# A change to a kernel

A Trainium2 kernel in Tile for eight cores. Each change is traced through the code before it is run; then its result is given, and at the end why.

## The inputs

From the reference program:

~~~python
kernel_name = 'mk_sandwich_d1_jaxref_r8_e3bcec'
~~~

The reference program's inputs, by name, type and shape, before any split over the cores:

~~~text
L0_attn_x: bfloat16 [8, 1024, 128]
L0_attn_W_in: bfloat16 [512, 128]
L0_attn_conv_w: bfloat16 [256, 4]
L0_attn_conv_b: bfloat16 [256]
L0_attn_W_x: bfloat16 [96, 256]
L0_attn_W_dt: bfloat16 [256, 64]
L0_attn_b_dt: bfloat16 [256]
L0_attn_A_log: bfloat16 [256, 16]
L0_attn_Dp: bfloat16 [256]
L0_attn_W_out: bfloat16 [128, 256]
L0_ffn_Wqkv: bfloat16 [384, 128]
L0_ffn_bqkv: bfloat16 [384]
L0_ffn_Wo: bfloat16 [128, 128]
L0_ffn_bo: bfloat16 [128]
L0_ffn_g1: bfloat16 [128]
L0_ffn_be1: bfloat16 [128]
L0_ffn_g2: bfloat16 [128]
L0_ffn_be2: bfloat16 [128]
L0_ffn_Wg: bfloat16 [8, 128]
L0_ffn_W1: bfloat16 [8, 128, 512]
L0_ffn_b1: bfloat16 [8, 512]
L0_ffn_W2: bfloat16 [8, 512, 128]
L0_ffn_b2: bfloat16 [8, 128]
~~~

## The kernel

This version passes the check below.

~~~python
from contextlib import ExitStack
import numpy as np
import concourse.bass as bass
import concourse.tile as tile
from concourse import mybir
F32 = mybir.dt.float32
F16 = mybir.dt.float16
BF16 = mybir.dt.bfloat16
I16 = mybir.dt.int16
ALU = mybir.AluOpType
AF = mybir.ActivationFunctionType
AX = mybir.AxisListType
PSUM = bass.MemoryType.PSUM
GROUP = [list(range(8))]
EPS = 1e-5
TS = [2, 2, 2, 2]
OFF = [0, 2, 4, 6]
NLOC = 4
BIG = 1e30
YLAG = 2
XWAIT = 5
EA = 8
def input_shard_spec():
    return {"L0_attn_x": (("core_a", "core_b", "hbm"), None, None)}
def bc(ap, dim, n):
    shape = list(ap.shape)
    shape.insert(dim, n)
    return ap.unsqueeze(dim).broadcast_to(shape)
def kernel(tc, ins, outs):
    nc = tc.nc
    out = outs[0]
    I = {k.replace("L0_attn_", "a_").replace("L0_ffn_", "f_"): v for k, v in ins.items()}
    V, S_, G, TE, SY = nc.vector, nc.scalar, nc.gpsimd, nc.tensor, nc.sync
    eye = np.eye(128, dtype=np.float32)
    bfn = mybir.dt.np(BF16)
    m32 = np.where((np.arange(32)[:, None] % 4) == (np.arange(32)[None, :] % 4), 0.0, -BIG)
    neg = np.zeros((16, 8, 4, 128), np.float32)
    for e in range(8):
        neg[e, e] = -BIG
    wts = np.tile(np.arange(8, 0, -1, dtype=np.float32)[None, :], (128, 1))
    cnp = np.concatenate([
        eye.astype(np.float16).view(np.int16),
        eye.astype(bfn).view(np.int16),
        np.tile(m32, (4, 1)).astype(bfn).view(np.int16),
        wts.astype(np.float16).view(np.int16),
    ], axis=1)
    const_d = nc.inline_tensor(np.ascontiguousarray(cnp), name="constpack")
    neg_d = nc.inline_tensor(np.ascontiguousarray(neg.astype(bfn)), name="negpack")
    NCON = cnp.shape[1]
    bcd = [nc.dram_tensor(f"bc_bounce{k}", [32, 128 * T], F16) for k, T in enumerate(TS)]
    TM = max(TS)
    zdd = [nc.dram_tensor(f"diag_bounce{q}", [128, 4, TM, 128], F16) for q in range(4)]
    evd = [nc.dram_tensor(f"gather{k}", [8, 128, T * 128], BF16) for k, T in enumerate(TS)]
    with ExitStack() as es:
        cst = es.enter_context(tc.tile_pool(name="cst", bufs=1))
        sp = es.enter_context(tc.tile_pool(name="sp", bufs=4))
        tl = es.enter_context(tc.tile_pool(name="tl", bufs=1))
        pst = es.enter_context(tc.tile_pool(name="pst", bufs=2, space=PSUM))
        psb = es.enter_context(tc.tile_pool(name="psb", bufs=2, space=PSUM))
        psy = es.enter_context(tc.tile_pool(name="psy", bufs=1, space=PSUM))
        psm = es.enter_context(tc.tile_pool(name="psm", bufs=3, space=PSUM))
        es.enter_context(nc.allow_non_contiguous_dma(reason="small and diagonal transfers"))
        def PT(shape, dt=F32):
            return pst.tile(shape, dt, name="pt", tag="pt")
        def PB(shape, dt=F32):
            return psb.tile(shape, dt, name="pb", tag="pb")
        def PM(shape, dt=F32):
            return psm.tile(shape, dt, name="pm", tag="pm")
        ET = mybir.EngineType
        es.enter_context(tc.manual_schedule(engines={ET.PE, ET.Activation, ET.DVE, ET.Pool, ET.SP}))
        xs = cst.tile([128, 8, 128], BF16, name="xs")
        def load_x(k):
            T = TS[k]
            SY.dma_start(xs[:, OFF[k]:OFF[k] + T, :], I["a_x"][0, 128 * OFF[k]:128 * (OFF[k] + T), :].rearrange("(p t) c -> p t c", t=T))
        load_x(0)
        cw = cst.tile([128, 2, 4], BF16, name="cw")
        S_.dma_start(cw[:], I["a_conv_w"].rearrange("(j p) k -> p j k", p=128))
        win = cst.tile([128, 4, 128], BF16, name="win")
        for w in range(2):
            S_.dma_start(win[:, 2 * w:2 * w + 2, :], I["a_W_in"][256 * w:256 * w + 256, :].rearrange("(j p) c -> p j c", p=128))
        con = cst.tile([128, NCON], I16, name="con")
        SY.dma_start(con[:], const_d[:, :])
        ident = con[:, 0:128].bitcast(F16)
        identb = con[:, 128:256].bitcast(BF16)
        mask32 = con[:, 256:288].bitcast(BF16)
        wts8 = con[:, 288:296].bitcast(F16)
        alog = cst.tile([128, 2, 16], BF16, name="alog")
        SY.dma_start(alog[:], I["a_A_log"].rearrange("(j p) n -> p j n", p=128))
        vrowa = cst.tile([4, 128], BF16, name="vrowa")
        vrowb = cst.tile([7, 128], BF16, name="vrowb")
        S_.dma_start(vrowa[0:2, :], I["a_conv_b"].rearrange("(j p) -> j p", p=128))
        S_.dma_start(vrowa[2:4, :], I["a_b_dt"].rearrange("(j p) -> j p", p=128))
        for k in range(1, len(TS)):
            load_x(k)
        wx = cst.tile([96, 256], BF16, name="wx")
        SY.dma_start(wx[:], I["a_W_x"][:, :])
        wdt = cst.tile([128, 2, 64], BF16, name="wdt")
        SY.dma_start(wdt[:], I["a_W_dt"].rearrange("(j p) r -> p j r", p=128))
        zt = cst.tile([128, 4 * TM * 128], F16, name="zt", tag="dgb0", bufs=2)
        G.memset(zt[:].bitcast(F32), 0.0)
        for q in (1, 2, 3, 0):
            SY.dma_start(zdd[q].rearrange("p a b c -> p (a b c)"), zt[:])
        for r0, nm, n in ((0, "a_Dp", 2), (2, "f_bqkv", 3), (5, "f_g1", 1), (6, "f_be1", 1)):
            SY.dma_start(vrowb[r0:r0 + n, :], I[nm].rearrange("(j p) -> j p", p=128))
        wout = cst.tile([128, 256], BF16, name="wout")
        wqkv = cst.tile([128, 3, 128], BF16, name="wqkv")
        wo = cst.tile([128, 128], BF16, name="wo")
        borow = cst.tile([1, 128], BF16, name="borow")
        wg = cst.tile([8, 128], BF16, name="wg")
        b2 = cst.tile([128, 128], BF16, name="b2")
        mb = cst.tile([128, 8, 4, 128], BF16, name="mb")
        gb2 = cst.tile([128, 2, 128], BF16, name="gb2")
        w1 = cst.tile([128, 8, 512], BF16, name="w1")
        w2 = cst.tile([128, 8, 4, 128], BF16, name="w2")
        nmTs = [cst.tile([128, 128 * TM], BF16, name=f"nmT{i}") for i in range(3)]
        def late_loads():
            SY.dma_start(wout[:], I["a_W_out"][:, :])
            SY.dma_start(wqkv[:], I["f_Wqkv"].rearrange("(j p) c -> p j c", p=128))
            SY.dma_start(wo[:], I["f_Wo"][:, :])
            SY.dma_start(borow[:], I["f_bo"][:].unsqueeze(0))
            SY.dma_start(wg[:], I["f_Wg"][:, :])
        def expert_loads():
            SY.dma_start(b2[8:16, :], I["f_b2"][:, :])
            SY.dma_start(mb[0:16, :, :, :], neg_d[:, :, :, :])
            for e in range(8):
                SY.dma_start(mb[8 + e:9 + e, e, :, :].rearrange("p f c -> p (f c)"), I["f_b1"][e:e + 1, :])
            SY.dma_start(w1[:], I["f_W1"].rearrange("e c f -> c e f"))
            SY.dma_start(w2[:], I["f_W2"].rearrange("e (t f) c -> f e t c", f=128))
            for k, nm in enumerate(["f_g2", "f_be2"]):
                SY.dma_start(gb2[:, k, :], I[nm][:].unsqueeze(0).broadcast_to([128, 128]))
        onesr = cst.tile([1, 128], BF16, name="onesr")
        V.memset(onesr[:], 1.0)
        zrow = cst.tile([1, 512], BF16, name="zrow")
        V.memset(zrow[:], 0.0)
        mhalf = cst.tile([128, 8], F32, name="mhalf")
        V.memset(mhalf[:], -0.5)
        aneg = cst.tile([128, 2, 16], F32, name="aneg")
        S_.activation(aneg[:], alog[:], AF.Exp)
        warm = cst.tile([128, 1], F32, name="warm")
        S_.activation(warm[:], aneg[:, 0, 0:1], AF.Silu)
        junk = cst.tile([128, 128], F16, name="junk")
        def rstd_a(dst, src, scale=1.0):
            V.tensor_scalar(dst, src, scale, EPS, ALU.mult, ALU.add)
            G.tensor_tensor(dst, dst, mhalf[:, :src.shape[-1]], ALU.pow)
        rstd = rstd_a
        mhalf = cst.tile([128, 8], F32, name="mhalf")
        V.memset(mhalf[:], -0.5)
        warm = cst.tile([128, 1], F32, name="warm")
        S_.activation(warm[:], mhalf[:, 0:1], AF.Silu)
        junk = cst.tile([128, 128], F16, name="junk")
        def rstd(dst, src, scale=1.0):
            n = src.shape[-1]
            V.tensor_scalar(dst, src, scale, EPS, ALU.mult, ALU.add)
            G.tensor_tensor(dst, dst, mhalf[:, :n], ALU.pow)
        st0 = cst.tile([128, 8, 6], F32, name="st0")
        mv0 = cst.tile([128, 8, 2], F32, name="mv0")
        rs0 = cst.tile([128, 8], F32, name="rs0")
        x0 = [sp.tile([128, T, 128], F16, name=f"x0{k}", tag="a", bufs=12) for k, T in enumerate(TS)]
        x0T = cst.tile([128, 1032], F16, name="x0T")
        V.memset(x0T[:, 0:8], 0.0)
        nmean = cst.tile([128, 8], F32, name="nmean")
        def ln_stats(lo, hi):
            for t in range(lo, hi):
                V.bn_stats(st0[:, t, :], xs[:, t, :])
            for t in range(lo, hi):
                V.bn_aggr(mv0[:, t, :], st0[:, t, :])
            rstd(rs0[:, lo:hi], mv0[:, lo:hi, 1])
        def ln_apply(k):
            for t in range(OFF[k], OFF[k] + TS[k]):
                V.tensor_scalar(x0[k][:, t - OFF[k], :], xs[:, t, :], mv0[:, t, 0:1], rs0[:, t:t + 1], ALU.subtract, ALU.mult)
        def x_transpose(k):
            T = TS[k]
            b0 = 128 * OFF[k]
            pT = PT([128, 512], F16)
            for t in range(T):
                TE.transpose(pT[:, t * 128:(t + 1) * 128], x0[k][:, t, :], ident)
            V.tensor_copy(x0T[:, 8 + b0:8 + b0 + 128 * T].rearrange("c (p t) -> c t p", t=T),
                          pT[:, 0:128 * T].rearrange("c (t p) -> c t p", t=T))
        T0 = TS[0]
        NCH = len(TS)
        wkT = cst.tile([128, 2, 4, 128], F16, name="wkT")
        wzT = cst.tile([128, 2, 128], F16, name="wzT")
        wxT = cst.tile([128, 2, 32], F16, name="wxT")
        wdelT = cst.tile([128, 2, 256], F16, name="wdelT")
        cw32 = cst.tile([128, 2, 4], F32, name="cw32")
        wsc = [sp.tile([128, 4, 128], F16, name="wsc", tag="a", bufs=12) for _ in range(2)]
        vec = cst.tile([128, 11], F32, name="vec")
        xc16 = cst.tile([128, 2, 1024], F16, name="xc16")
        zs16 = cst.tile([128, 2, 1024], F16, name="zs16")
        delta = cst.tile([128, 2, 1024], F32, name="delta")
        uT = cst.tile([128, 8, 256], F16, name="uT")
        bT = cst.tile([128, T0, NLOC], F32, name="bT")
        bc16 = [cst.tile([32, 128 * T], F16, name=f"bc16_{k}") for k, T in enumerate(TS)]
        cbc, dgb = {}, {}
        def conv_proj(c0, L):
            for j in range(2):
                pm = PM([128, 512])
                for q in range(4):
                    o = 8 + c0 - 3 + q
                    TE.matmul(pm[:, :L], wkT[:, j, q, :], x0T[:, o:o + L], start=(q == 0), stop=(q == 3))
                S_.activation(xc16[:, j, c0:c0 + L], pm[:, :L], AF.Silu, bias=vec[:, j:j + 1])
        def bc_proj(k):
            T = TS[k]
            c0, L = 128 * OFF[k], 128 * T
            pm = PT([32, 512])
            for j in range(2):
                TE.matmul(pm[:, :L], wxT[:, j, :], xc16[:, j, c0:c0 + L], start=(j == 0), stop=(j == 1))
            V.tensor_copy(bc16[k][:], pm[:, :L])
            SY.dma_start(bcd[k][:, :], bc16[k][:])
        def bc_spread(k, quarters):
            T = TS[k]
            L = 128 * T
            for q in quarters:
                cbc[k, q] = cst.tile([128, 4, 128 * TM], F16, name=f"cbc{k}", tag=f"cbc{q}", bufs=2)
                if (k, q) not in dgb:
                    dgb[k, q] = cst.tile([128, 4, TM, 128], F16, name=f"dgb{k}", tag=f"dgb{q}", bufs=2)
                if not (k == 0 and 4 * q < NLOC):
                    zv = bass.AP(zdd[q], 0, [[T * 128, 4], [128, T], [4 * TM * 128 + 1, 128], [1, 1]])
                    SY.dma_start(zv, bc16[k][4 * q:4 * q + 4, :].rearrange("n (b p) -> n b p", p=128).unsqueeze(3))
                SY.dma_start(cbc[k, q][:, :, :L], bcd[k][16 + 4 * q:20 + 4 * q, :].unsqueeze(0).broadcast_to([128, 4, L]))
                if not (k == 0 and 4 * q < NLOC):
                    SY.dma_start(dgb[k, q][:, :, 0:T, :].rearrange("p n b c -> p n (b c)"),
                                 zdd[q].rearrange("p a b c -> p (a b c)")[:, 0:4 * L].rearrange("p (n f) -> p n f", n=4))
        def b_local():
            pb = PT([128, T0, NLOC])
            for t in range(T0):
                for j in range(2):
                    TE.matmul(pb[:, t, :], xc16[:, j, t * 128:(t + 1) * 128], wxT[:, j, 0:NLOC], start=(j == 0), stop=(j == 1))
            V.tensor_copy(bT[:], pb[:])
            dgb[0, 0] = cst.tile([128, 4, TM, 128], F16, name="dgb0", tag="dgb0", bufs=2)
            for n in range(NLOC):
                for t in range(T0):
                    V.tensor_scalar(dgb[0, 0][:, n, t, :], ident, bT[:, t, n:n + 1], None, ALU.mult)
        def z_proj(c0, L):
            for j in range(2):
                pm = (PM, PB)[j]([128, 512])
                TE.matmul(pm[:, :L], wzT[:, j, :], x0T[:, 8 + c0:8 + c0 + L], start=True, stop=True)
                S_.activation(zs16[:, j, c0:c0 + L], pm[:, :L], AF.Silu)
        def delta_proj(c0, L):
            for jo in range(2):
                pm = (PM, PB)[jo]([128, 512])
                for j in range(2):
                    TE.matmul(pm[:, :L], wdelT[:, j, jo * 128:(jo + 1) * 128], xc16[:, j, c0:c0 + L], start=(j == 0), stop=(j == 1))
                S_.activation(delta[:, jo, c0:c0 + L], pm[:, :L], AF.Softplus, bias=vec[:, 2 + jo:3 + jo])
        def u_prep(k):
            T = TS[k]
            c0, L = 128 * OFF[k], 128 * T
            u16 = sp.tile([128, 2, 128 * TM], F16, name="u16", tag="u16", bufs=2)
            V.tensor_tensor(u16[:, :, :L], delta[:, :, c0:c0 + L], xc16[:, :, c0:c0 + L], ALU.mult)
            pu = PT([128, 4, 256], F16)
            for b in range(T):
                for j in range(2):
                    TE.transpose(pu[:, b, j * 128:(j + 1) * 128], u16[:, j, b * 128:(b + 1) * 128], ident)
            V.tensor_copy(uT[:, OFF[k]:OFF[k] + T, :], pu[:, :T, :])
        c1 = 128 * T0
        ln_stats(0, T0)
        V.tensor_copy(cw32[:], cw[:])
        for i in range(8):
            j, k = divmod(i, 4)
            if i % 3 == 2:
                G.tensor_scalar(wsc[j][:, k, :], win[:, j, :], cw32[:, j, k:k + 1], 0.0, ALU.mult, ALU.add)
            else:
                V.tensor_scalar(wsc[j][:, k, :], win[:, j, :], cw32[:, j, k:k + 1], None, ALU.mult)
        ln_apply(0)
        x_transpose(0)
        V.tensor_scalar(aneg[:], aneg[:], -1.0, None, ALU.mult)
        pk = PM([128, 2, 4, 128], F16)
        for j in range(2):
            for k in range(4):
                TE.transpose(pk[:, j, k, :], wsc[j][:, k, :], ident)
            (S_.copy if j == 0 else V.tensor_copy)(wkT[:, j, :, :], pk[:, j, :, :])
        pva = PT([128, 4], BF16)
        TE.transpose(pva[:], vrowa[:], identb[:4, :4])
        S_.copy(vec[:, 0:4], pva[:])
        px = PT([128, 2, 96], BF16)
        for j in range(2):
            TE.transpose(px[:, j, :], wx[:, j * 128:(j + 1) * 128], identb[:96, :96])
        pdt = PT([64, 2, 128], BF16)
        for j in range(2):
            TE.transpose(pdt[:, j, :], wdt[:, j, :], identb)
        wdtT = cst.tile([64, 256], BF16, name="wdtT")
        S_.copy(wxT[:], px[:, :, 64:96])
        S_.copy(wdtT[:], pdt[:].rearrange("r j d -> r (j d)"))
        conv_proj(0, c1)
        pdl = PT([128, 2, 256])
        for j in range(2):
            TE.matmul(pdl[:, j, :], wx[:64, j * 128:(j + 1) * 128], wdtT[:], start=True, stop=True)
        V.tensor_copy(wdelT[:], pdl[:])
        bc_proj(0)
        delta_proj(0, c1)
        b_local()
        bc_spread(0, range(4))
        late_loads()
        ln_stats(T0, 8)
        u_prep(0)
        for k in range(1, NCH):
            ln_apply(k)
        for k in range(1, NCH):
            x_transpose(k)
        pvb = PT([128, 8], BF16)
        TE.transpose(pvb[:, 0:7], vrowb[:], identb[:7, :7])
        V.tensor_copy(vec[:, 4:11], pvb[:, 0:7])
        V.tensor_scalar(nmean[:], mv0[:, :, 0], -1.0, None, ALU.mult)
        ddp = cst.tile([128, 2, 128], BF16, name="ddp")
        for j in range(2):
            G.tensor_scalar(ddp[:, j, :], identb, vec[:, 4 + j:5 + j], 0.0, ALU.mult, ALU.add)
        pz = PT([128, 2, 128], BF16)
        for j in range(2):
            TE.transpose(pz[:, j, :], win[:, 2 + j, :], identb)
        V.tensor_copy(wzT[:], pz[:])
        def late_memsets():
            G.memset(b2[:], 0.0)
            G.memset(mb[:].bitcast(F32), 0.0)
            for i in range(3):
                G.memset(nmTs[i][:].bitcast(F32), 0.0)
        def conv_rest():
            pa = PM([128, 2, c1])
            pl = [PM([128, 512]) for _ in range(2)]
            parts = [(pa[:, j, :], j, c1, 512 - c1) for j in range(2)] + [(pl[j][:], j, 512, 512) for j in range(2)]
            for pm, j, c0, L in parts:
                for q in range(4):
                    o = 8 + c0 - 3 + q
                    TE.matmul(pm[:, :L], wkT[:, j, q, :], x0T[:, o:o + L], start=(q == 0), stop=(q == 3))
                    if q % 2 and L == 512:
                        yield
                if L < 512:
                    yield
            for pm, j, c0, L in parts:
                S_.activation(xc16[:, j, c0:c0 + L], pm[:, :L], AF.Silu, bias=vec[:, j:j + 1])
            for h in range(2):
                for j in range(2):
                    pm = PM([128, 512])
                    TE.matmul(pm[:], wzT[:, j, :], x0T[:, 8 + 512 * h:520 + 512 * h], start=True, stop=True)
                    S_.activation(zs16[:, j, 512 * h:512 * h + 512], pm[:], AF.Silu)
            yield
        def delta_rest():
            pa = PM([128, 2, c1])
            pl = [PM([128, 512]) for _ in range(2)]
            parts = [(pa[:, j, :], j, c1, 512 - c1) for j in range(2)] + [(pl[j][:], j, 512, 512) for j in range(2)]
            for pm, jo, c0, L in parts:
                for j in range(2):
                    TE.matmul(pm[:, :L], wdelT[:, j, jo * 128:(jo + 1) * 128], xc16[:, j, c0:c0 + L], start=(j == 0), stop=(j == 1))
                yield
            for pm, jo, c0, L in parts:
                S_.activation(delta[:, jo, c0:c0 + L], pm[:, :L], AF.Softplus, bias=vec[:, 2 + jo:3 + jo])
            yield
        def bc_rest(k):
            T = TS[k]
            c0, L = 128 * OFF[k], 128 * T
            pm = PT([32, 512])
            for j in range(2):
                TE.matmul(pm[:, :L], wxT[:, j, :], xc16[:, j, c0:c0 + L], start=(j == 0), stop=(j == 1))
            yield
            V.tensor_copy(bc16[k][:], pm[:, :L])
            SY.dma_start(bcd[k][:, :], bc16[k][:])
            yield
        def u_rest(k):
            T = TS[k]
            c0, L = 128 * OFF[k], 128 * T
            u16 = sp.tile([128, 2, 128 * TM], F16, name="u16", tag="u16", bufs=2)
            V.tensor_tensor(u16[:, :, :L], delta[:, :, c0:c0 + L], xc16[:, :, c0:c0 + L], ALU.mult)
            yield
            pu = PT([128, 4, 256], F16)
            for b in range(T):
                for j in range(2):
                    TE.transpose(pu[:, b, j * 128:(j + 1) * 128], u16[:, j, b * 128:(b + 1) * 128], ident)
            yield
            V.tensor_copy(uT[:, OFF[k]:OFF[k] + T, :], pu[:, :T, :])
            yield
        woutT = cst.tile([128, 2, 128], F16, name="woutT")
        wqkvT = cst.tile([128, 3, 128], F16, name="wqkvT")
        woT = cst.tile([128, 128], F16, name="woT")
        wgT = cst.tile([128, 8], F16, name="wgT")
        wsum = cst.tile([128, 3], F32, name="wsum")
        qb = cst.tile([128, 1], F32, name="qb")
        bvc = cst.tile([128, 1], F16, name="bvc")
        bo32 = cst.tile([1, 128], F32, name="bo32")
        bos = cst.tile([1, 1], F32, name="bos")
        bo16 = cst.tile([1, 128], F16, name="bo16")
        ones16 = cst.tile([1, 128], F16, name="ones16")
        def late_weights():
            po = PT([128, 6, 128], BF16)
            for j in range(2):
                TE.transpose(po[:, j, :], wout[:, j * 128:(j + 1) * 128], identb)
            for j in range(3):
                TE.transpose(po[:, 2 + j, :], wqkv[:, j, :], identb)
            TE.transpose(po[:, 5, :], wo[:], identb)
            yield
            V.tensor_reduce(wsum[:, 0:2], po[:, 0:2, :], AX.X, ALU.add)
            V.tensor_reduce(wsum[:, 2:3], po[:, 5, :], AX.X, ALU.add)
            yield
            V.tensor_scalar(wsum[:], wsum[:], -1.0 / 128.0, None, ALU.mult)
            V.tensor_scalar(qb[:], vec[:, 6:7], qsc, None, ALU.mult)
            V.tensor_copy(bvc[:], vec[:, 8:9])
            yield
            for j in range(2):
                S_.activation(woutT[:, j, :], po[:, j, :], AF.Identity, bias=wsum[:, j:j + 1])
            yield
            S_.activation(woT[:], po[:, 5, :], AF.Identity, bias=wsum[:, 2:3])
            S_.activation(wqkvT[:, 0, :], po[:, 2, :], AF.Copy, scale=qsc)
            yield
            S_.copy(wqkvT[:, 1:3, :], po[:, 3:5, :])
            pg = PT([128, 8], BF16)
            TE.transpose(pg[:], wg[:], identb[:8, :8])
            pbo = PT([1, 128])
            TE.matmul(pbo[:], bvc[:], woT[:], start=True, stop=True)
            yield
            S_.copy(wgT[:], pg[:])
            V.tensor_tensor(bo32[:], pbo[:], borow[:], ALU.add)
            yield
            V.tensor_reduce(bos[:], bo32[:], AX.X, ALU.add)
            yield
            V.tensor_scalar(bos[:], bos[:], -1.0 / 128.0, None, ALU.mult)
            yield
            V.tensor_scalar(bo16[:], bo32[:], bos[:, 0:1], None, ALU.add)
            yield
        qsc = float(1.0 / np.sqrt(32.0))
        V.memset(ones16[:], 1.0)
        sb = [cst.tile([128, T, 2, 128], F16, name=f"sb{k}") for k, T in enumerate(TS)]
        rb = [cst.tile([128, T, 2, 128], F16, name=f"rb{k}") for k, T in enumerate(TS)]
        cc = es.enter_context(tc.collective(replica_groups=GROUP, shared_outs=[r[:] for r in rb] + [e[:, :, :] for e in evd], sems=2 * NCH))
        ypt, at, bt, ht, cht = {}, {}, {}, {}, {}
        half = [(k, n, j) for k in range(NCH) for n in range(16) for j in range(2)]
        def geom(k):
            return TS[k], OFF[k], 128 * TS[k], 128 * OFF[k]
        def emit_exp(i):
            k, n, j = half[i]
            T, o0, L, l0 = geom(k)
            a = sp.tile([128, 128 * TM], F32, name="a", tag="a", bufs=12)
            S_.activation(a[:, :L], delta[:, j, l0:l0 + L], AF.Exp, scale=aneg[:, j, n:n + 1])
            at[i] = a
        def emit_b(st):
            k, n, _ = half[2 * st]
            T, o0, L, l0 = geom(k)
            b = psb.tile([128, 2, 256], F32, name="pb", tag="pb")
            for j in range(2):
                for i in range(T):
                    TE.matmul(b[:, j, 128 * i:128 * i + 128], uT[:, o0 + i, j * 128:(j + 1) * 128], dgb[k, n // 4][:, n % 4, i, :], start=True, stop=True)
            bt[st] = b
        def emit_scan(i):
            k, n, j = half[i]
            T, o0, L, l0 = geom(k)
            if j == 0:
                ht[k, n] = sp.tile([128, 2, 128 * TM], F16, name="h", tag="h", bufs=19)
            init = 0.0 if k == 0 else ht[k - 1, n][:, j, 128 * TS[k - 1] - 1:128 * TS[k - 1]]
            V.tensor_tensor_scan(ht[k, n][:, j, :L], at[i][:, :L], bt[i // 2][:, j, :L], init, ALU.mult, ALU.add)
        def emit_ch(st):
            k, n, _ = half[2 * st]
            L = 128 * TS[k]
            ch = sp.tile([128, 2, 128 * TM], F16, name="ch", tag="ch", bufs=4)
            G.tensor_tensor(ch[:, :, :L], ht[k, n][:, :, :L], bc(cbc[k, n // 4][:, n % 4, :L], 1, 2), ALU.mult)
            cht[st] = ch
        def emit_y(st):
            k, n, _ = half[2 * st]
            T, o0, L, l0 = geom(k)
            if n == 0:
                yp = psy.tile([128, 2, 128 * TM], F32, name="yp", tag="yp")
                ypt[k] = yp
                TE.matmul(yp[:, :, :], onesr[:], zrow[:, 0:256 * TM], start=True, stop=False, skip_group_check=True)
                for j in range(2):
                    TE.matmul(yp[:, j, :L], ddp[:, j, :], xc16[:, j, l0:l0 + L], start=False, stop=False, skip_group_check=True)
            for j in range(2):
                TE.matmul(ypt[k][:, j, :L], ident, cht[st][:, j, :L], start=False, stop=(n == 15), skip_group_check=True)
        moe_in = {}
        def chain(k):
            T, o0, L, l0 = geom(k)
            yp = ypt[k]
            PC = PB if scan_done else PT
            yz = tl.tile([128, 2, TM, 128], F16, name="yz", tag="yz")
            for j in range(2):
                V.tensor_tensor(yz[:, j, :T, :].rearrange("d t p -> d p t"), yp[:, j, :L].rearrange("d (p t) -> d p t", t=T),
                                zs16[:, j, l0:l0 + L].rearrange("d (p t) -> d p t", t=T), ALU.mult)
                yield j and "f"
            pout = PC([128, 4, 128])
            for t in range(T):
                for j in range(2):
                    TE.matmul(pout[:, t, :], yz[:, j, t, :], woutT[:, j, :], start=(j == 0), stop=(j == 1))
            yield "f"
            ss = tl.tile([128, 6, 4], F32, name="ss", tag="ss", bufs=2)
            for t in range(T):
                S_.activation(junk[:], pout[:, t, :], AF.Square, accum_out=ss[:, 0, t:t + 1])
            yield
            yield "s"
            rstd_a(ss[:, 1, :T], ss[:, 0, :T], 1.0 / 128.0)
            yield
            yield
            for t in range(T):
                V.scalar_tensor_tensor(sb[k][:, t, 0, :], pout[:, t, :], ss[:, 1, t:t + 1], xs[:, o0 + t, :], ALU.mult, ALU.add)
            yield "f"
            for t in range(T):
                S_.activation(junk[:], sb[k][:, t, 0, :], AF.Square, bias=nmean[:, o0 + t:o0 + t + 1], accum_out=ss[:, 2, t:t + 1])
            yield
            yield "s"
            rstd_a(ss[:, 3, :T], ss[:, 2, :T], 1.0 / 128.0)
            yield
            yield
            for t in range(T):
                V.tensor_scalar(sb[k][:, t, 1, :], sb[k][:, t, 0, :], mv0[:, o0 + t, 0:1], ss[:, 3, t:t + 1], ALU.subtract, ALU.mult)
            inc = cc.remote_dma_broadcast_einops(rb[k][:].rearrange("p t w c -> p (t w c)"), sb[k][:].rearrange("p t w c -> p (t w c)"),
                                                 remote_sem=cc.sems[2 * k], rearrange="R (S g a) f -> S (g R a) f", sizes={"g": 4, "a": 4})
            cc.wait_inc(cc.sems[2 * k], inc, acquire=[rb[k][:]])
            for _ in range(3 if scan_done else XWAIT):
                yield
            r = rb[k]
            pT = PC([128, 512], F16)
            for t in range(T):
                TE.transpose(pT[:, t * 128:(t + 1) * 128], r[:, t, 1, :], ident)
            yield "f"
            x2T = tl.tile([128, 128 * TM], F16, name="x2T", tag="x2T")
            S_.copy(x2T[:, :L], pT[:, :L])
            yield
            pqk, pv = PC([128, 2, 256]), PC([128, TM, 128])
            TE.matmul(pqk[:, 0, :L], wqkvT[:, 0, :], x2T[:, :L], start=True, stop=True)
            TE.matmul(pqk[:, 1, :L], wqkvT[:, 1, :], x2T[:, :L], start=True, stop=True)
            for t in range(T):
                TE.matmul(pv[:, t, :], x2T[:, t * 128:(t + 1) * 128], wqkvT[:, 2, :], start=True, stop=True)
            yield "f"
            qT = tl.tile([128, 128 * TM], F16, name="qT", tag="qT")
            kT = tl.tile([128, 128 * TM], F16, name="kT", tag="kT")
            vv = tl.tile([128, TM, 128], F16, name="vv", tag="vv")
            S_.activation(qT[:, :L], pqk[:, 0, :L], AF.Identity, bias=qb[:, 0:1])
            S_.activation(kT[:, :L], pqk[:, 1, :L], AF.Identity, bias=vec[:, 7:8])
            yield "f"
            S_.copy(vv[:, :T, :], pv[:, :T, :])
            yield "s"
            mx = tl.tile([128, 4, TM], F32, name="mx", tag="mx")
            sm = tl.tile([128, 4, TM], F32, name="sm", tag="sm")
            Sx = tl.tile([128, 4, TM, 32], F32, name="Sx", tag="Sx")
            E16 = tl.tile([128, 4, TM, 32], F16, name="E16", tag="E16")
            P16 = tl.tile([128, 4, TM, 32], F16, name="P16", tag="P16")
            PTr = tl.tile([128, 4, TM, 32], F16, name="PTr", tag="PTr")
            def scores(h):
                Sp = PC([128, 4, 32])
                TE.matmul(Sp[:, :T, :], identb, bc(mask32, 1, T), start=True, stop=False, skip_group_check=True)
                for t in range(T):
                    for g in range(4):
                        c0 = t * 128 + 32 * g
                        TE.matmul(Sp[32 * g:32 * g + 32, t, :], qT[32 * h:32 * h + 32, c0:c0 + 32], kT[32 * h:32 * h + 32, c0:c0 + 32],
                                  start=False, stop=True, tile_position=(32 * h, 32 * g), skip_group_check=True)
                return Sp
            for h in (0, 2):
                S2 = [scores(h), scores(h + 1)]
                yield
                yield "s"
                for i in range(2):
                    V.tensor_reduce(mx[:, h + i, :T], S2[i][:, :T, :], AX.X, ALU.max)
                for i in range(2):
                    V.tensor_tensor(Sx[:, h + i, :T, :], S2[i][:, :T, :], bc(mx[:, h + i, :T], 2, 32), ALU.subtract)
                yield "f"
            S_.activation(E16[:, :, :T, :], Sx[:, :, :T, :], AF.Exp)
            yield
            yield "s"
            V.tensor_reduce(sm[:, :, :T], E16[:, :, :T, :], AX.X, ALU.add)
            V.reciprocal(sm[:, :, :T], sm[:, :, :T])
            yield "f"
            V.tensor_tensor(P16[:, :, :T, :], E16[:, :, :T, :], bc(sm[:, :, :T], 3, 32), ALU.mult)
            V.transpose(PTr[:, :, :T, :], P16[:, :, :T, :])
            yield "f"
            oT = tl.tile([128, TM, 4, 32], F16, name="oT", tag="oT")
            def pv_out(g):
                O = PC([128, 4, 32])
                for t in range(T):
                    for h in range(4):
                        TE.matmul(O[32 * h:32 * h + 32, t, :], vv[32 * g:32 * g + 32, t, 32 * h:32 * h + 32], PTr[32 * g:32 * g + 32, h, t, :],
                                  start=True, stop=True, tile_position=(32 * g, 32 * h), skip_group_check=True)
                return O
            for g in (0, 2):
                O2 = [pv_out(g), pv_out(g + 1)]
                yield "f"
                for i in range(2):
                    S_.copy(oT[:, :T, g + i, :], O2[i][:, :T, :])
                yield
            py = PC([128, 4, 128])
            for t in range(T):
                TE.matmul(py[:, t, :], oT[:, t, :, :], woT[:], start=True, stop=False)
                TE.matmul(py[:, t, :], ones16[:], bo16[:], start=False, stop=False)
                TE.matmul(py[:, t, :], x2T[:, t * 128:(t + 1) * 128], ident, start=False, stop=True)
            yield "f"
            for t in range(T):
                S_.activation(junk[:], py[:, t, :], AF.Square, accum_out=ss[:, 4, t:t + 1])
            yield
            yield "s"
            yield "s"
            rstd_a(ss[:, 5, :T], ss[:, 4, :T], 1.0 / 128.0)
            yield
            yield
            yn = tl.tile([128, TM, 128], F16, name="yn", tag="yn")
            for t in range(T):
                S_.activation(yn[:, t, :], py[:, t, :], AF.Copy, scale=ss[:, 5, t:t + 1])
            yield "f"
            pyT = PC([128, 512], F16)
            for t in range(T):
                TE.transpose(pyT[:, t * 128:(t + 1) * 128], yn[:, t, :], ident)
            yield "f"
            yT = tl.tile([128, 128 * TM], F16, name="yT", tag="yT", bufs=3)
            S_.activation(yT[:, :L], pyT[:, :L], AF.Identity, scale=vec[:, 9:10], bias=vec[:, 10:11])
            yield
            lg = PC([128, 4, 8])
            for t in range(T):
                TE.matmul(lg[:, t, :], yT[:, t * 128:(t + 1) * 128], wgT[:], start=True, stop=True)
            yield
            yield "s"
            m1 = tl.tile([128, 4], F32, name="m1", tag="m1")
            mk = tl.tile([128, 4, 8], F32, name="mk", tag="mk")
            mkb = tl.tile([128, 4, 16], BF16, name="mkb", tag="mkb")
            V.tensor_reduce(m1[:, :T], lg[:, :T, :], AX.X, ALU.max)
            V.tensor_tensor(mk[:, :T, :], lg[:, :T, :], bc(m1[:, :T], 2, 8), ALU.is_equal)
            V.tensor_tensor(mk[:, :T, :], mk[:, :T, :], bc(wts8, 1, T), ALU.mult)
            V.tensor_reduce(m1[:, :T], mk[:, :T, :], AX.X, ALU.max)
            V.tensor_tensor(mkb[:, :T, 0:8], mk[:, :T, :], bc(m1[:, :T], 2, 8), ALU.is_lt)
            V.tensor_tensor(mkb[:, :T, 8:16], mk[:, :T, :], bc(m1[:, :T], 2, 8), ALU.is_equal)
            yield "f"
            pmk = PC([16, 512], BF16)
            for t in range(T):
                TE.transpose(pmk[:, t * 128:(t + 1) * 128], mkb[:, t, :], identb)
            yield "f"
            nmT = nmTs[k % 3]
            S_.copy(nmT[0:16, :L], pmk[:, :L])
            moe_in[k] = (yT, nmT)
            yield
        def moe(k, ACC):
            T, o0, L, l0 = geom(k)
            yT, nmT = moe_in[k]
            acc = ACC([128, TM, 128])
            TE.matmul(acc[:, :T, :], onesr[:], zrow[:, :L], start=True, stop=False, skip_group_check=True)
            for t in range(T):
                TE.matmul(acc[:, t, :], yT[:, t * 128:(t + 1) * 128], ident, start=False, stop=False, skip_group_check=True)
                TE.matmul(acc[:, t, :], nmT[:, t * 128:(t + 1) * 128], b2[:], start=False, stop=False, skip_group_check=True)
            yield
            F = 4 // T
            units = [(e, f0) for e in range(8) for f0 in range(0, 4, F)]
            def first(u):
                e, f0 = units[u]
                ph = PM([128, F, L])
                phs[u] = ph
                for f in range(F):
                    TE.matmul(ph[:, f, :], w1[:, e, (f0 + f) * 128:(f0 + f + 1) * 128], yT[:, :L], start=True, stop=False)
                    TE.matmul(ph[:, f, :], mb[:, e, f0 + f, :], nmT[:, :L], start=False, stop=True)
                    yield "f"
            def relu(u, ph):
                h16 = tl.tile([128, 512], F16, name="h16", tag="h16", bufs=4)
                hv = h16[:, :F * L].rearrange("p (f l) -> p f l", f=F)
                if scan_done and u % 2 == 1 and not ends:
                    V.tensor_scalar(hv, ph[:], 0.0, None, ALU.max)
                else:
                    S_.activation(hv, ph[:], AF.Relu)
                return hv
            def second(u, hv):
                e, f0 = units[u]
                for f in range(F):
                    for t in range(T):
                        TE.matmul(acc[:, t, :], hv[:, f, t * 128:(t + 1) * 128], w2[:, e, f0 + f, :], start=False,
                                  stop=(e == 7 and f0 + f == 3), skip_group_check=True)
            phs, hvs = {}, {}
            NU = len(units)
            for u in range(NU + 2):
                if 1 <= u <= NU:
                    hvs[u - 1] = relu(u - 1, phs.pop(u - 1))
                if u < NU:
                    yield from first(u)
                if u >= 2:
                    second(u - 2, hvs.pop(u - 2))
                yield
            yield "matmuls done"
            yield
            st = tl.tile([128, 4, 6], F32, name="st", tag="st")
            mv = tl.tile([128, 4, 2], F32, name="mv", tag="mv")
            rs = tl.tile([128, 4], F32, name="rs", tag="rs")
            w = tl.tile([128, TM, 128], F32, name="w", tag="w")
            z = tl.tile([128, TM, 128], F16, name="z", tag="z")
            def stats(src):
                for t in range(T):
                    V.bn_stats(st[:, t, :], src[:, t, :])
                yield
                for t in range(T):
                    V.bn_aggr(mv[:, t, :], st[:, t, :])
                yield "f"
                rstd_a(rs[:, :T], mv[:, :T, 1])
                yield "f"
            yield from stats(acc)
            for t in range(T):
                V.scalar_tensor_tensor(w[:, t, :], acc[:, t, :], mv[:, t, 0:1], gb2[:, 0, :], ALU.subtract, ALU.mult)
            yield "accumulator free"
            yield "s"
            for t in range(T):
                V.scalar_tensor_tensor(z[:, t, :], w[:, t, :], rs[:, t:t + 1], gb2[:, 1, :], ALU.mult, ALU.add)
            yield
            yield from stats(z)
            for t in range(T):
                V.tensor_scalar(w[:, t, :], z[:, t, :], mv[:, t, 0:1], None, ALU.subtract)
            yield
            yield "s"
            fin = tl.tile([128, TM, 128], BF16, name="fin", tag="fin", bufs=2)
            for t in range(T):
                V.scalar_tensor_tensor(fin[:, t, :], w[:, t, :], rs[:, t:t + 1], rb[k][:, t, 0, :], ALU.mult, ALU.add)
            inc = cc.remote_dma_broadcast_einops(evd[k][:, :, :], fin[:, :T, :].rearrange("p t c -> p (t c)"),
                                                 remote_sem=cc.sems[2 * k + 1], repeat="R p f -> S R p f")
            cc.wait_inc(cc.sems[2 * k + 1], inc, acquire=[evd[k][:, :, :]])
            for _ in range(0 if scan_done else XWAIT):
                yield
            src = bass.AP(evd[k], 0, [[4 * T * 128, 8], [32 * T * 128, 32], [1, 4 * T * 128]])
            SY.dma_start(out[:, l0:l0 + L, :].rearrange("s (b x) c -> s b (x c)", b=32), src)
            yield
        scan_done = False
        def prep():
            yield from conv_rest()
            late_memsets()
            yield from bc_rest(1)
            for q in range(4):
                bc_spread(1, [q])
                yield
            yield from bc_rest(2)
            yield from delta_rest()
            warm_ok.append(1)
            for k in range(1, NCH):
                if k == 3:
                    yield from bc_rest(3)
                yield from u_rest(k)
                if k == 1:
                    yield from late_weights()
        warm_ok = []
        def adv(g):
            r = next(g, "end")
            while r == ("s" if scan_done else "f"):
                r = next(g, "end")
            return r
        def finished(g):
            return adv(g) == "end"
        mq, ends, held = [], [], set()
        def PY(shape, dt=F32):
            return psy.tile(shape, dt, name="yp", tag="yp")
        def step_ends():
            for e in list(ends):
                r = adv(e[0])
                if r == "accumulator free":
                    held.discard(e[1])
                elif r == "end":
                    ends.remove(e)
        def step_moe():
            if mq:
                if mq[0][1] is None:
                    pool = PM if not scan_done else PB if mq[0][0] == NCH - 1 else PY
                    if pool in held or (pool is PM and held):
                        return
                    held.add(pool)
                    mq[0] = (moe(mq[0][0], pool), pool)
                if adv(mq[0][0]) == "matmuls done":
                    ends.append(mq.pop(0))
        def keep_warm():
            pm = PM([128, 512])
            TE.matmul(pm[:], ident, x0T[:, 0:512], start=True, stop=True)
        NH, NS = len(half), len(half) // 2
        for i in range(EA):
            emit_exp(i)
        emit_b(0)
        side = [prep()]
        for i in range(NH):
            k, n, j = half[i]
            st = i // 2
            if i + EA < NH:
                emit_exp(i + EA)
            if j == 0 and st + 1 < NS:
                emit_b(st + 1)
            emit_scan(i)
            if j == 1:
                emit_ch(st)
                if st >= YLAG:
                    emit_y(st - YLAG)
                    kk, nn, _ = half[2 * (st - YLAG)]
                    if nn == 15:
                        side.append((kk, chain(kk)))
                if n % 4 == 3 and 0 < k < NCH - 1:
                    bc_spread(k + 1, [n // 4])
            if i == 12:
                expert_loads()
            for g in list(side):
                if isinstance(g, tuple):
                    if finished(g[1]):
                        side.remove(g)
                        mq.append((g[0], None))
                elif finished(g):
                    side.remove(g)
            step_ends()
            if i % 5 in (0, 2, 4) and i < NH - 5:
                step_moe()
            if j == 0 and not mq and warm_ok:
                keep_warm()
        for st in range(NS - YLAG, NS):
            emit_y(st)
        scan_done = True
        side.append((NCH - 1, chain(NCH - 1)))
        while side or mq or ends:
            r = "f"
            for g in list(side):
                r = adv(g[1])
                if r == "end":
                    side.remove(g)
                    mq.append((g[0], None))
            step_ends()
            step_moe()
            if r is None:
                step_moe()
~~~

## The check

Each version is built for the chip and then run in the instruction-level simulator with its race detector on. The run must end, and the outputs must be finite and agree with the reference within bounds. A version can fail by a data race, a semaphore race, a deadlock, NaN or inf, wrong values, a read of memory that it has not written, or a refusal by the build. The simulator fills memory that was never written with NaN and refuses most reads of bytes that still belong to an earlier tile. Tile gives a tile its slot at its first write; tiles of one tag take their slots in the order in which the code first writes them, while other ready work may be reordered; a deadlock over slots is found when the kernel is built. The race detector takes semaphore waits and drains, with what follows from them, as order. Queue order serves between TensorE's matmuls and transposes, except in the row-tile case below; on another engine it does not order a compute instruction's write after an earlier compute instruction's read, whatever the distance. It also counts as data races, when nothing orders them, two engines on one PSUM bank and 32-partition quadrant, reads included; two matmuls from different row tiles of one tiling mode into one bank and quadrant; and two Pool instructions in which different Q7 cores both read or both write the same 16 partitions, the cores being counted from each operand's start partition. A wait on an engine's compute instruction covers its earlier compute instructions. Most reads of SBUF or PSUM bytes last written under another tensor's name are refused, padding included.

## Change 1, to the kernel above

~~~diff
--- before.py
+++ after.py
@@ -242,7 +242,7 @@
                 for j in range(2):
                     TE.matmul(pm[:, :L], wdelT[:, j, jo * 128:(jo + 1) * 128], xc16[:, j, c0:c0 + L], start=(j == 0), stop=(j == 1))
                 S_.activation(delta[:, jo, c0:c0 + L], pm[:, :L], AF.Softplus, bias=vec[:, 2 + jo:3 + jo])
-        def u_prep(k):
+        def u_prep(k, between):
             T = TS[k]
             c0, L = 128 * OFF[k], 128 * T
             u16 = sp.tile([128, 2, 128 * TM], F16, name="u16", tag="u16", bufs=2)
@@ -251,6 +251,7 @@
             for b in range(T):
                 for j in range(2):
                     TE.transpose(pu[:, b, j * 128:(j + 1) * 128], u16[:, j, b * 128:(b + 1) * 128], ident)
+            between()
             V.tensor_copy(uT[:, OFF[k]:OFF[k] + T, :], pu[:, :T, :])
         c1 = 128 * T0
         ln_stats(0, T0)
@@ -263,12 +264,13 @@
                 V.tensor_scalar(wsc[j][:, k, :], win[:, j, :], cw32[:, j, k:k + 1], None, ALU.mult)
         ln_apply(0)
         x_transpose(0)
+        for j in range(2):
+            pk = PM([128, 4, 128], F16)
+            for k in range(4):
+                TE.transpose(pk[:, k, :], wsc[j][:, k, :], ident)
+            V.tensor_copy(wkT[:, j, :, :], pk[:])
+        ln_stats(T0, 8)
         V.tensor_scalar(aneg[:], aneg[:], -1.0, None, ALU.mult)
-        pk = PM([128, 2, 4, 128], F16)
-        for j in range(2):
-            for k in range(4):
-                TE.transpose(pk[:, j, k, :], wsc[j][:, k, :], ident)
-            (S_.copy if j == 0 else V.tensor_copy)(wkT[:, j, :, :], pk[:, j, :, :])
         pva = PT([128, 4], BF16)
         TE.transpose(pva[:], vrowa[:], identb[:4, :4])
         S_.copy(vec[:, 0:4], pva[:])
@@ -291,23 +293,27 @@
         b_local()
         bc_spread(0, range(4))
         late_loads()
-        ln_stats(T0, 8)
-        u_prep(0)
-        for k in range(1, NCH):
-            ln_apply(k)
-        for k in range(1, NCH):
-            x_transpose(k)
-        pvb = PT([128, 8], BF16)
-        TE.transpose(pvb[:, 0:7], vrowb[:], identb[:7, :7])
-        V.tensor_copy(vec[:, 4:11], pvb[:, 0:7])
-        V.tensor_scalar(nmean[:], mv0[:, :, 0], -1.0, None, ALU.mult)
+        u_prep(0, lambda: [ln_apply(k) for k in range(1, NCH)])
+        def x_rest():
+            yield
+            for k in range(1, NCH):
+                x_transpose(k)
+                yield
+            pvb = PT([128, 8], BF16)
+            TE.transpose(pvb[:, 0:7], vrowb[:], identb[:7, :7])
+            V.tensor_copy(vec[:, 4:11], pvb[:, 0:7])
+            V.tensor_scalar(nmean[:], mv0[:, :, 0], -1.0, None, ALU.mult)
+            for j in range(2):
+                G.tensor_scalar(ddp[:, j, :], identb, vec[:, 4 + j:5 + j], 0.0, ALU.mult, ALU.add)
+            yield
+            pz = PT([128, 2, 128], BF16)
+            for j in range(2):
+                TE.transpose(pz[:, j, :], win[:, 2 + j, :], identb)
+            yield
+            yield
+            V.tensor_copy(wzT[:], pz[:])
+            yield
         ddp = cst.tile([128, 2, 128], BF16, name="ddp")
-        for j in range(2):
-            G.tensor_scalar(ddp[:, j, :], identb, vec[:, 4 + j:5 + j], 0.0, ALU.mult, ALU.add)
-        pz = PT([128, 2, 128], BF16)
-        for j in range(2):
-            TE.transpose(pz[:, j, :], win[:, 2 + j, :], identb)
-        V.tensor_copy(wzT[:], pz[:])
         def late_memsets():
             G.memset(b2[:], 0.0)
             G.memset(mb[:].bitcast(F32), 0.0)
@@ -340,6 +346,8 @@
             for pm, jo, c0, L in parts:
                 for j in range(2):
                     TE.matmul(pm[:, :L], wdelT[:, j, jo * 128:(jo + 1) * 128], xc16[:, j, c0:c0 + L], start=(j == 0), stop=(j == 1))
+                yield
+            while now[0] < 21:
                 yield
             for pm, jo, c0, L in parts:
                 S_.activation(delta[:, jo, c0:c0 + L], pm[:, :L], AF.Softplus, bias=vec[:, 2 + jo:3 + jo])
@@ -703,22 +711,22 @@
             yield
         scan_done = False
         def prep():
+            yield from x_rest()
+            late_memsets()
             yield from conv_rest()
-            late_memsets()
+            side.append(delta_rest())
+            yield
+            yield
             yield from bc_rest(1)
-            for q in range(4):
-                bc_spread(1, [q])
-                yield
-            yield from bc_rest(2)
-            yield from delta_rest()
+            bc_spread(1, range(4))
+            while now[0] < 23:
+                yield
+            for k in range(1, NCH):
+                yield from u_rest(k)
+                if k + 1 < NCH:
+                    yield from bc_rest(k + 1)
             warm_ok.append(1)
-            for k in range(1, NCH):
-                if k == 3:
-                    yield from bc_rest(3)
-                yield from u_rest(k)
-                if k == 1:
-                    yield from late_weights()
-        warm_ok = []
+        warm_ok, now = [], [0]
         def adv(g):
             r = next(g, "end")
             while r == ("s" if scan_done else "f"):
@@ -757,6 +765,7 @@
         for i in range(NH):
             k, n, j = half[i]
             st = i // 2
+            now[0] = i
             if i + EA < NH:
                 emit_exp(i + EA)
             if j == 0 and st + 1 < NS:
@@ -771,7 +780,9 @@
                         side.append((kk, chain(kk)))
                 if n % 4 == 3 and 0 < k < NCH - 1:
                     bc_spread(k + 1, [n // 4])
-            if i == 12:
+            if i == 9:
+                side.append(late_weights())
+            if i == 14:
                 expert_loads()
             for g in list(side):
                 if isinstance(g, tuple):
~~~

### Trace

1. The hunks, in order:
- `u_prep(k, between)` calls `between()` after the transposes into `pu` (tag pt) and before the `uT` copy.
- `pk` becomes two PM tiles [128,4,128] F16, both copied on Vector. `ln_stats(T0, 8)` moves up (st0, mv0, rs0).
- `ln_apply(1..3)` becomes the `between` callback. The x transposes, `vec[:,4:11]`, `nmean`, `ddp` and `wzT` move into the generator `x_rest`.
- `delta_rest` gains a hold until `now[0]` is 21.
- `prep` is reordered, and `delta_rest` becomes its own side entry.
- `now[0] = i`; `late_weights` starts at i=9; `expert_loads` moves from 12 to 14.

2. `pk`: each tile is 4·128·2 = 1024 B, inside one bank. PM has 3 slots: pk0 and pk1, then the two `conv_proj` tiles, the second reusing pk0's slot after its copy. Vector reads of F16 PSUM into SBUF F16 are legal, as the Trainium skill's PSUM page allows reads of any dtype. `wkT` is fully written for j=0 and 1 before `conv_proj` reads it.

3. Moved `ln_stats`: `xs[:, 2:8]` comes from `load_x(1..3)`, issued much earlier. It writes columns 2..7 of mv0 and rs0, disjoint from `ln_apply(0)`. `ln_apply(1..3)` reads rs0 after the Pool `pow`, an edge that Tile tracks through the tile. The negation of `aneg` stays before the first `emit_exp`. Nothing here loses its producer.

4. Timetable of `prep`, one advance per i, with "f" skipped while scanning. `x_rest`: i=0 a bare yield; i=1, 2, 3 `x_transpose(1..3)`; i=4 `pvb`, `vec`, `nmean`, `ddp`; i=5 `pz` transposes; i=6 idle; i=7 the `wzT` copy. i=8: `late_memsets` and the first part of `conv_rest`; i=9 the second; i=10..13 the two 512-column parts; i=14 the Silu activations and the z projection. i=15 appends `delta_rest` and yields; i=16 yields. i=17 and 18 are `bc_rest(1)`; i=19 is `bc_spread(1, range(4))`, then the hold through i=22.

5. Is `ddp` read before it is written? `emit_y(0)` is emitted at st=2, j=1, i=5; `ddp` is emitted at i=4. The tile object is made after `x_rest` is defined but before the generator runs, so the name resolves. `xc16` for chunk 0 is ready. The margin is one trip, and it is enough, since tracing order gives the dependency.

6. Slots of tag "a" (12): could the delayed transposes deadlock them? First writes: wsc0, wsc1, x0[0], x0[1..3] make 6; `emit_exp(0..7)` adds 8. a0..a5 take the empty slots, a6 and a7 two of the three freed by `x_transpose(0)` and the `pk` transposes. At i=0, a8 can take the third of them. At i=1, `emit_exp(9)` is emitted before `x_transpose(1)`, so it may wait for that tile's last reader.
Does that reader depend on Scalar work behind exp(9)? On TensorE, in front of the transposes, stand b(0) and b(1), which take the two psb slots once `delta_proj`'s PB tile is evacuated by an earlier Softplus. The transposes need x0[1] (Vector, long before) and a pt slot. The pt tile before is `pu`, whose copy precedes the scans. No edge returns to exp(9).
At i=2, b(2) needs b(0) freed by scans 0 and 1, which need only exps 0 and 1; then transposes(2) need at most the evacuation of an earlier pt tile, on Vector after scan(0) or so. exp(10) has a free slot by then. At i=3, transposes(3) need the copy of `pT1`, behind scan(1); exp(11) has a free slot by then. There may be a stall but no cycle, as nothing that stands ahead of these transposes on TensorE needs the exps that may wait for their tiles.

7. pt slots (2) later: `pz` lives i=5..7 alone. `late_weights` starts at i=9 with `po`, 6·128·2 = 1536 B; at i=14 its last read (`wqkvT[:,1:3]`) precedes `pg` and `pbo` in the text, so `pbo` can take its slot. At i=15 both are read, before `bc_rest(1)` at i=17. `u_rest(3)` copies its `pu` at i=35, ahead of chain(0) in the side list. No generator waits on a pt tile that needs a later instruction of its own engine.

8. `late_weights` inputs: `vec[:,6:7]` and `vec[:,8:9]` are written at i=4; wout, wqkv, wo, borow and wg by `late_loads`. `qsc` is bound before the loop. It ends by about i=19, while chain(0) first appears at i=35 and uses `woutT` afterwards. Moving it out of `prep` leaves every read covered.

9. Memsets against loads: `late_memsets` is emitted at i=8 and `expert_loads` at i=14, so the zeros precede b2, mb and b1 rows. The other order would zero the weights; it does not occur.

10. PM in `delta_rest`: i=16..19 write four parts in three tiles, i=20 holds, i=21 activates all. `conv_rest`'s PM tiles and its z tiles are all read by activations emitted at i=14. `keep_warm` needs `warm_ok`, and `step_moe` needs `mq`, both later than 21, so nobody asks for PM during the hold.

11. Is `delta` on time? The first chunk-1 exp is half 32, emitted at i=24; Softplus is at i=21. `u_rest(1)` runs at 23, 24, 25; `emit_b(16)` is emitted at i=30 and reads `uT[:, 2:4]`. `dgb[1,q]` and `cbc[1,q]` exist from i=19. `dgb[1,0]` is the third tile of tag dgb0 and takes zt's slot after its four stores.

12. `bc_rest(2)`: i=26, 27; `u_rest(2)`: 28..30; `bc_rest(3)`: 31, 32; `u_rest(3)`: 33..35. `bc_spread(2,[0])` comes at i=39 and `bc_spread(3,[0])` at i=71, both after their `bcd` stores. Each chunk is projected once.

13. Control flow: the loop walks `list(side)`, so appending within `prep` is safe; `delta_rest` first advances at i=16 and ends at 22. All plain generators finish long before the tail, where `g[1]` needs a tuple. `now` and `side` are bound before the generators run.

14. Weighing: no fault has been found. The riskiest new access is exp(9..11) asking for a slot of tag "a" ahead, in the text, of the transposes of x0[1..3]; it closes because `TE.transpose(pT..., x0[k]...)` depends on no Scalar instruction behind those exps. Next is `ddp`, written at i=4 for a read at i=5. The forecast is a pass, with a small remainder for a slot deadlock at build.

Verdict before the run: it passes the check (chance of passing: 86 in 100).

### Result

The version passed the check.

## Why change 1 passed

A near version read memory that it had not written, or went out of bounds:

~~~text
concourse.bass_interp.WorkerFailure: Worker process crashed during simulation: 1 (exit code 1), 2 (exit code 1), 3 (exit code 1), 4 (exit code 1), 5 (exit code 1), 6 (exit code 1), 7 (exit code 1), 8 (exit code 1)
Worker 1 raised RuntimeError: Attempt to read data for sbuf tensor delta_198 (id: 56) accessed memory that's uninitialized
(The other workers' errors are in this exception's `raised`, and on stderr.)
~~~

From that version to this one:

~~~diff
--- before.py
+++ after.py
@@ -715,10 +715,9 @@
             late_memsets()
             yield from conv_rest()
+            side.append(delta_rest())
             yield
             yield
             yield from bc_rest(1)
             bc_spread(1, range(4))
-            side.append(delta_rest())
-            yield from late_weights()
             while now[0] < 23:
                 yield
@@ -782,4 +781,6 @@
                 if n % 4 == 3 and 0 < k < NCH - 1:
                     bc_spread(k + 1, [n // 4])
+            if i == 9:
+                side.append(late_weights())
             if i == 14:
                 expert_loads()
~~~

The place that decides it is `delta` for chunk 1; `ddp`, written at trip 4 and read at 5, has a smaller margin but was not at fault in either version. `emit_exp(i + EA)` with EA = 8 emits half 32, the first chunk-1 exp, at the top of trip 24, ahead of that trip's side generators.

Here `side.append(delta_rest())` runs at trip 15. The generator writes its four matmul parts at trips 16 to 19, holds at 20 under `while now[0] < 21`, and emits the Softplus writes at 21, three trips early.

In the near version the append stood after `bc_spread(1, range(4))`, at trip 19. The parts then fell at 20 to 23 and the Softplus at 24, after exp 32 in the code. That fits the message, a read of uninitialized `delta_198`. The message does not name the reader, but exp 32 is the only read of `delta` that the near version places before its write: exp 33 follows at 25 and `u_rest(1)` at 29.

The rule comes from the message and the check: most reads need an earlier write in the code, as exp 32's does, since Tile draws no edge to a later one.

The near version also ran `late_weights` inside `prep`, ten yields from 19 to 28. That put the `uT` copy of `u_rest(1)` at 31, behind `emit_b(16)` at 30; not run, as the earlier read crashed first. Starting it at i = 9 lets `u_rest(1)` finish at 25.

On a chip. No chip run of this version is shown, and a pass in the simulator leaves that open.

The trace in hindsight. The forecast was right. Step 11 decided it: Softplus at 21, exp 32 at 24, the `uT` copy at 25, `emit_b(16)` at 30 all recount correctly, and the near version shows what losing that margin costs. One detail in step 6 is false: for transposes(2), "on Vector after scan(0) or so". `pT1` takes the slot of `b_local`'s `pb` and `pT2` that of `pu`, whose copy precedes every scan; the no-cycle finding stands. Step 14 ranked the exp slots above `delta`, though `delta` is where the near version broke. The build's success settles the doubt about a slot deadlock.

To carry over. When generators advanced once per loop trip are reordered, count the trip at which each tile is written and compare it with the earliest lookahead read, including whether that read stands before the generators within the trip.
